# A change to a kernel

A Trainium2 kernel in raw Bass. Each change is traced through the code before it is run; then its result is given, and at the end why.

## The inputs

From the reference program:

~~~python
kernel_name = 'mk_flamingo_gated_d1_seqx_r8_9073a9'
~~~

The reference program's inputs, by name, type and shape:

~~~text
x: float32 [32, 64, 512]
ctx_4096: float32 [32, 64, 512]
g_xattn: float32 [1]
g_ffn: float32 [1]
L0_xattn_Wq: float32 [4096, 512]
L0_xattn_Wk: float32 [1024, 512]
L0_xattn_Wv: float32 [1024, 512]
L0_xattn_Wd: float32 [512, 4096]
L0_ffn_gate_w: float32 [1792, 512]
L0_ffn_gate_su: float32 [1792, 4]
L0_ffn_gate_sv: float32 [4, 512]
L0_ffn_up_w: float32 [1792, 512]
L0_ffn_up_su: float32 [1792, 4]
L0_ffn_up_sv: float32 [4, 512]
L0_ffn_down_w: float32 [512, 1792]
L0_ffn_down_su: float32 [512, 4]
L0_ffn_down_sv: float32 [4, 1792]
~~~

## The kernel

This version passes the check below. Parts that the changes do not touch are left out, as marked.

~~~python
from contextlib import ExitStack
import concourse.bass as bass
from concourse import mybir
F32 = mybir.dt.float32
F32R = mybir.dt.float32r
ALU = mybir.AluOpType
ACT = mybir.ActivationFunctionType
AX = mybir.AxisListType
ds = bass.ds
P = 128
B, S, D = 32, 64, 512
T = B * S
TT = T // P
KC = D // P
HKV, G, DK = 8, 4, 128
C = 256
NCH = T // C
CB = C // S
CT = C // P
NU = HKV * NCH
NORM = NU - NCH + 3
I = 1792
NJ = I // P
NP = 3 * NJ
FC = 512
NFC = T // FC
FT = FC // P
NIG = NJ // 2
R = 4
SCALE = float(DK) ** -0.5
MASKED = -3.0e38
EPS = 1e-5
def bass_flamingo_gated_block(nc, x, ctx_t, g_xattn, g_ffn, w1, wq, wd, wf, sf_l, sf_r, out):
    with ExitStack() as es:
        def sb(name, shape, dt=F32, stack=es):
            return stack.enter_context(nc.sbuf_tensor(name, shape, dt))
        def sem(name):
            return es.enter_context(nc.semaphore(name))
        kd = nc.dram_tensor("k_scratch", [HKV, NCH, P, C], F32).ap()
        vd = nc.dram_tensor("v_scratch", [HKV, NCH, P, CT, DK], F32).ap()
        ed = nc.dram_tensor("ffn_eff_scratch", [NP, P, D], F32).ap()
# ... lines 42 to 56 left out
        X = sb("X", [P, TT, D])
# ... lines 58 to 67 left out
            c_hi = [sb(f"c_hi{p}", [P, KC, C], F32R, one) for p in range(2)]
            c_lo = [sb(f"c_lo{p}", [P, KC, C], F32R, one) for p in range(2)]
            k_st = sb("k_st", [P, HKV, C], F32, one)
            v_st = sb("v_st", [P, 2, 4, CT, DK], F32, one)
        with ExitStack() as two:
            wq_hi = sb("wq_hi", [P, G, KC, DK], F32R, two)
            wq_lo = sb("wq_lo", [P, G, KC, DK], F32R, two)
            wq_raw = sb("wq_raw", [P, G, KC, DK], F32, two)
            k_sb = sb("k_sb", [P, C], F32, two)
            v_raw = sb("v_raw", [P, 2, CT, DK], F32, two)
            q_sb = sb("q_sb", [P, CB, G, S], F32, two)
            prob = sb("prob", [P, CB * G // 2, S], F32, two)
            wd_hi = sb("wd_hi", [P, 2, G, D], F32R, two)
            wd_lo = sb("wd_lo", [P, 2, G, D], F32R, two)
            wd_raw = sb("wd_raw", [P, G, D], F32, two)
            e_raw = sb("e_raw", [P, D], F32, two)
            e_eff = sb("e_eff", [P, D], F32, two)
            el_raw = sb("el_raw", [P, P], F32, two)
            er_raw = sb("er_raw", [P, D], F32, two)
            el = sb("el", [P, P], F32R, two)
            er = sb("er", [P, D], F32R, two)
            pt_hh = sb("pt_hh", [P, 2, CT, G * S], F32R, two)
            pt_lo = sb("pt_lo", [P, CT, G * S], F32R, two)
            v_hl = sb("v_hl", [P, 2, CT, DK], F32R, two)
            o_hi = sb("o_hi", [P, G, C], F32R, two)
            o_lo = sb("o_lo", [P, G, C], F32R, two)
        with ExitStack() as three:
            d_hi = [sb(f"d_hi{t}", [P, FC], F32R, three) for t in range(2)]
            d_lo = [sb(f"d_lo{t}", [P, FC], F32R, three) for t in range(2)]
            s_sb = [sb(f"s_sb{t}", [P, FC], F32, three) for t in range(2)]
            d_sb = [sb(f"d_sb{t}", [P, FC], F32, three) for t in range(2)]
            sb("over_attention", [P, 4, D], F32, three)
            sb("over_k_v_q_prob", [P, 9, C], F32, three)
            gu_hi = [sb(f"gu_hi{t}", [P, 2, KC, P], F32R, three) for t in range(2)]
            sb("over_wd_hi1", [P, G, D], F32, three)
            gu_lo = [sb(f"gu_lo{t}", [P, 2, KC, P], F32R, three) for t in range(2)]
            sb("over_wd_lo1", [P, G, D], F32, three)
            dn_hi = [sb(f"dn_hi{t}", [P, D], F32R, three) for t in range(2)]
            dn_lo = [sb(f"dn_lo{t}", [P, D], F32R, three) for t in range(2)]
            f_raw = [sb(f"f_raw{t}", [P, 3, D], F32, three) for t in range(1)]
            sb("over_attention_2", [P, 38, P], F32, three)
            f_raw.append(sb("f_raw1", [P, 3, D], F32, three))
        bank = [es.enter_context(nc.psum_tensor(f"bank{i}", [P, 512], F32)) for i in range(8)]
        d_x = sem("d_x")
        d_g = sem("d_g")
        W1_PARTS = [(0, 1), (1, 2)] + [(n, n + 2) for n in range(2, HKV + 2 * KC, 2)]
        d_w1 = [sem(f"d_w1_{n}") for n in range(len(W1_PARTS))]
        d_c0, a_c0, v_c0 = sem("d_c0"), sem("a_c0"), sem("v_c0")
        d_c = sem("d_c")
        d_ko = [sem(f"d_ko{n}") for n in range(4)]
        d_vo = [sem(f"d_vo{n}") for n in range(2)]
        d_k, d_v, d_wq, d_wd = sem("d_k"), sem("d_v"), sem("d_wq"), sem("d_wd")
# ... lines 120 to 127 left out
        a_tanh, a_w1, a_chi, a_k, a_xt = sem("a_tanh"), sem("a_w1"), sem("a_chi"), sem("a_k"), sem("a_xt")
        v_wk, v_wvh, v_wv, v_v = sem("v_wk"), sem("v_wvh"), sem("v_wv"), sem("v_v")
        v_bn, v_ln, v_eps, v_xn, v_xt = sem("v_bn"), sem("v_ln"), sem("v_eps"), sem("v_xn"), sem("v_xt")
        p_k, p_v, p_xt = sem("p_k"), sem("p_v"), sem("p_xt")
        p_q, p_s, p_pt, p_o, p_y, p_e = sem("p_q"), sem("p_s"), sem("p_pt"), sem("p_o"), sem("p_y"), sem("p_e")
        a_q, a_exp, a_pt, a_o, a_wq, a_wd = (sem("a_q"), sem("a_exp"), sem("a_pt"), sem("a_o"), sem("a_wq"),
                                             sem("a_wd"))
        v_add, v_max, v_sub, v_sum, v_inv, v_p = (sem("v_add"), sem("v_max"), sem("v_sub"), sem("v_sum"),
                                                  sem("v_inv"), sem("v_p"))
        v_o, v_y, v_e, v_lr = sem("v_o"), sem("v_y"), sem("v_e"), sem("v_lr")
        a_v, v_vl, v_pt = sem("a_v"), sem("v_vl"), sem("v_pt")
        p_g = [sem(f"p_g{t}") for t in range(2)]
        p_d, p_yf = sem("p_d"), sem("p_yf")
        a_s, a_d = sem("a_s"), sem("a_d")
        a_f = [sem(f"a_f{t}") for t in range(2)]
        v_m, v_d, v_yf = sem("v_m"), sem("v_d"), sem("v_yf")
        def w1_loaded(eng, n):
            eng.wait_ge(d_w1[n // 2 + 1 if n else 0], 16)
        def d_used(eng, u, t):
            eng.wait_ge(p_d if t == 0 else p_yf, u if t == 0 else FT * u)
        def f32(ap):
            return ap.bitcast(F32)
        def three_pass(eng, to, pairs, waits=()):
            terms = [t for (ah, al), (bh, bl) in pairs for t in ((ah, bh), (ah, bl), (al, bh))]
            for n, (a, b) in enumerate(terms):
                for pair, semaphore, value in waits:
                    if n == 3 * pair:
                        eng.wait_ge(semaphore, value)
                last = eng.matmul(to, a, b, start=(n == 0), stop=(n == len(terms) - 1))
            return last
        def ln_stats(v, tile, m):
            if not (isinstance(m, int) and m == 0):
                v.wait_ge(v_xn, 2 * m)
            for p in range(2):
                v.bn_stats(bn[:, p, :], X[:, ds(tile + p, 1), :].rearrange("p a d -> p (a d)")).then_inc(v_bn, 1)
            v.wait_ge(v_bn, 2 * m + 2)
            v.tensor_tensor(mean[:, :], bn[:, :, 1], bn[:, :, 4], ALU.add).then_inc(v_ln, 1)
            v.tensor_tensor(half_gap[:, :], bn[:, :, 1], bn[:, :, 4], ALU.subtract).then_inc(v_ln, 1)
            v.tensor_tensor(veps[:, :], bn[:, :, 2], bn[:, :, 5], ALU.add).then_inc(v_ln, 1)
            v.wait_ge(v_ln, 6 * m + 3)
            v.tensor_scalar(mean[:, :], mean[:, :], 0.5, None, ALU.mult).then_inc(v_ln, 1)
            v.scalar_tensor_tensor(half_gap[:, :], half_gap[:, :], 0.25, half_gap[:, :], ALU.mult,
                                   ALU.mult).then_inc(v_ln, 1)
            v.tensor_scalar(veps[:, :], veps[:, :], 1.0 / D, EPS, ALU.mult, ALU.add).then_inc(v_ln, 1)
            v.wait_ge(v_ln, 6 * m + 6)
            v.tensor_tensor(veps[:, :], veps[:, :], half_gap[:, :], ALU.add).then_inc(v_eps, 1)
        def ln_pow(g, m):
            g.wait_ge(v_eps, m + 1)
            g.tensor_tensor(rstd[:, :], veps[:, :], neg_half[:, :], ALU.pow).then_inc(g_pow, 1)
        def ln_apply(v, tile, m):
            if not (isinstance(m, int) and m == 0):
                v.wait_ge(p_xt, 2 * m)
            v.wait_ge(g_pow, m + 1)
            for p in range(2):
                v.tensor_scalar(xn[:, p, :], X[:, ds(tile + p, 1), :].rearrange("p a d -> p (a d)"),
                                mean[:, p:p + 1], rstd[:, p:p + 1], ALU.subtract, ALU.mult).then_inc(v_xn, 1)
        def ln_transpose(t, n, p, bk, lag):
            if not (isinstance(n, int) and n < lag):
                t.wait_ge(v_xt, n - lag + 1)
            t.wait_ge(v_xn, n + 1)
            for k in range(KC):
                last = t.transpose(bk[:, k * P:(k + 1) * P], xn[:, p, k * P:(k + 1) * P], ident[:, :])
            last.then_inc(p_xt, 1)
        def ln_hi(a, tile, n, bk):
            a.wait_ge(p_xt, n + 1)
            a.activation(xt_hi[:, :, ds(tile * P, P)], bk[:, :].rearrange("p (k t) -> p k t", k=KC),
                         ACT.Copy).then_inc(a_xt, 1)
        def ln_lo(v, tile, n, bk):
            v.wait_ge(a_xt, n + 1)
            v.tensor_tensor(xt_lo[:, :, ds(tile * P, P)], bk[:, :].rearrange("p (k t) -> p k t", k=KC),
                            f32(xt_hi[:, :, ds(tile * P, P)]), ALU.subtract).then_inc(v_xt, 1)
        block = es.enter_context(nc.Block())
        @block.sync
        def _(sp):
            def load_c(c):
                sp.wait_ge(a_chi, c)
                sp.wait_ge(c_split, c)
                sp.dma_start(c_raw[:, :, :], ctx_t[ds(c, 1)].rearrange("a p k t -> (a p) k t")).then_inc(d_c, 16)
            def store_k(c):
                for n in range(4):
                    sp.wait_ge(a_k, 4 * c + n + 1)
                    sp.dma_start(kd.rearrange("h c p t -> c p h t")[ds(c, 1)].rearrange("a p h t -> (a p) h t")
                                 [:, 2 * n:2 * n + 2, :],
                                 k_st[:, 2 * n:2 * n + 2, :]).then_inc(d_ko[n], 16)
            def store_v(c):
                for n in range(2):
                    sp.wait_ge(v_v, 4 * c + 2 * n + 2)
                    sp.dma_start(vd.rearrange("h c p t d -> c p h (t d)")[ds(c, 1)]
                                 .rearrange("a p h n -> (a p) h n")[:, 4 * n:4 * n + 4, :],
                                 v_st[:, n, :, :, :].rearrange("p h t d -> p h (t d)")).then_inc(d_vo[n], 16)
            def load_w1(part):
                i, j = W1_PARTS[part]
                sp.dma_start(w1_raw[:, i:j, :], w1[i:j].rearrange("n p d -> p n d")).then_inc(d_w1[part], 16)
# ... lines 221 to 236 left out
                load_c(c + 2)
                store_k(c)
                store_v(c)
            store_k(NCH - 2)
            store_v(NCH - 2)
            def load_k(u):
                sp.dma_start(k_sb[:, :], kd.rearrange("h c p t -> (h c) p t")[ds(u, 1)]
                             .rearrange("a p t -> (a p) t")).then_inc(d_k, 16)
            def load_v(u):
                for copy in range(2):
                    sp.dma_start(v_raw[copy * S:(copy + 1) * S, :, :, :].rearrange("p b t d -> p b (t d)"),
                                 vd.rearrange("h c (b p) t d -> (h c) p b (t d)", b=2)[ds(u, 1)]
                                 .rearrange("a p b n -> (a p) b n")).then_inc(d_v, 16)
            def load_e(m):
                sp.dma_start(e_raw[:, :], wf[ds(m, 1)].rearrange("a p d -> (a p) d")).then_inc(d_e, 16)
            def load_lr(m):
                sp.dma_start(el_raw[:, :], sf_l[ds(m, 1)].rearrange("a p d -> (a p) d")).then_inc(d_lr, 16)
                sp.dma_start(er_raw[:, :], sf_r[ds(m, 1)].rearrange("a p d -> (a p) d")).then_inc(d_lr, 16)
            for n in range(4):
                sp.wait_ge(d_ko[n], 16 * (NCH - 1))
            for n in range(2):
                sp.wait_ge(d_vo[n], 16 * (NCH - 1))
            sp.wait_ge(p_k, 4 * NCH)
            load_k(0)
            load_v(0)
            store_k(NCH - 1)
            store_v(NCH - 1)
            sp.wait_ge(p_v, 4 * NCH)
            load_lr(0)
            load_e(0)
            def unit_dmas(i, e_now, e_next):
                sp.wait_ge(v_vl, 2 * i + 2)
                load_v(i + 1)
                sp.wait_ge(p_s, i + 1)
                load_k(i + 1)
                if e_next:
                    sp.wait_ge(v_lr, 5 * i + 5)
                    load_lr(i + 1)
                if e_now:
                    sp.wait_ge(v_e, i + 1)
                    sp.dma_start(ed[ds(i, 1)].rearrange("a p d -> (a p) d"), e_eff[:, :]).then_inc(d_eo, 16)
                if e_next:
                    load_e(i + 1)
            for n in range(4):
                sp.wait_ge(d_ko[n], 16 * NCH)
            for n in range(2):
                sp.wait_ge(d_vo[n], 16 * NCH)
            with sp.Fori(0, NP - 1) as i:
                unit_dmas(i, True, True)
            unit_dmas(NP - 1, True, False)
            def load_f(ig, t):
                sp.dma_start(f_raw[t][:, :, :], ed.rearrange("(j n) p d -> j p n d", n=3)[ds(2 * ig + t, 1)]
                             .rearrange("a p n d -> (a p) n d")).then_inc(d_f[t], 16)
            sp.wait_ge(d_eo, 16 * NP)
            for t in range(2):
                load_f(0, t)
            with sp.Fori(NP, NU - 1) as i:
                unit_dmas(i, False, False)
            with sp.Fori(1, NIG) as ig:
                for t in range(2):
                    sp.wait_ge(g_f[t], 3 * ig)
                    load_f(ig, t)
            with sp.Fori(0, NFC - 1) as c:
                sp.wait_ge(v_yf, FT * ((NIG - 1) * NFC + c + 1))
                sp.dma_start(out[ds(FT * c, FT)].rearrange("n p d -> p n d"),
                             X[:, ds(FT * c, FT), :]).then_inc(d_out, 16)
            for n in range(TT - FT, TT):
                sp.wait_ge(v_yf, FT * (NIG - 1) * NFC + n + 1)
# ... lines 305 to 307 left out
        def _(pe):
            pe.wait_ge(g_const, 6)
            def keys(c, p, first):
# ... lines 311 to 313 left out
                for h in range(HKV):
# ... lines 315 to 323 left out
                    if h % 2:
                        last.then_inc(p_k, 1)
            def values(c, p, first):
                for n in range(4):
                    half, t = n // 2, n % 2
                    if first and t == 0:
                        pe.wait_ge(v_wv, 4 * (half + 1))
                    if not (first and n < 2):
                        pe.wait_ge(v_v, 4 * c + n - 1)
                    three_pass(pe, bank[2 + t][:, :],
                               [((c_hi[p][:, k, t * P:(t + 1) * P], c_lo[p][:, k, t * P:(t + 1) * P]),
                                 (wv_hi[:, half, k, :], wv_lo[:, half, k, :])) for k in range(KC)]).then_inc(p_v, 1)
            def transposes(m):
                for p in range(2):
                    ln_transpose(pe, 2 * m + p, p, bank[4 + p], 2)
# ... lines 339 to 342 left out
            def chunk(c, q):
                keys(c, q, False)
                transposes(c - 2)
                values(c, q, False)
# ... lines 347 to 351 left out
            def queries(u):
                at = ds((u % NCH) * C, C)
                if isinstance(u, int):
                    pe.wait_ge(a_xt, 2 * u + 2)
                    pe.wait_ge(v_xt, 2 * u + 2)
                for e in range(G):
                    if e % 2 == 0 and not (isinstance(u, int) and u == 0):
                        pe.wait_ge(a_q, 2 * u + e // 2 - 1)
                    pe.wait_ge(g_wq, 4 * (u // NCH) + e + 1)
                    last = three_pass(pe, bank[e // 2][:, (e % 2) * C:(e % 2 + 1) * C],
                                      [((wq_hi[:, e, k, :], wq_lo[:, e, k, :]), (xt_hi[:, k, at], xt_lo[:, k, at]))
                                       for k in range(KC)])
                    if e % 2:
                        last.then_inc(p_q, 1)
            def effective(m):
                pe.wait_ge(v_lr, 5 * m + 5)
                if not (isinstance(m, int) and m == 0):
                    pe.wait_ge(v_e, m)
                pe.matmul(bank[3][:, :], el[:, :], er[:, :], start=True, stop=True).then_inc(p_e, 1)
            def prob_transposes(u):
                pe.wait_ge(v_p, u + 1)
                for s in range(4):
                    last = pe.transpose(bank[2][:, s * P:(s + 1) * P],
                                        prob[:, 2 * s:2 * s + 2, :].rearrange("p b k -> p (b k)"), ident[:, :])
                last.then_inc(p_pt, 1)
            def output(u, t):
                if t == 0:
                    pe.wait_ge(a_o, 2 * u + 2)
                    pe.wait_ge(v_o, 2 * u + 2)
                    pe.wait_ge(g_wd, 4 * (u // NCH) + 4)
                par = (u // NCH) % 2
                if not (isinstance(u, int) and u == 0):
                    pe.wait_ge(v_y, 2 * u + t - 1)
                three_pass(pe, bank[6 + t][:, :],
                           [((o_hi[:, e, t * P:(t + 1) * P], o_lo[:, e, t * P:(t + 1) * P]),
                             (wd_hi[:, ds(par, 1), e, :].rearrange("p a d -> p (a d)"),
                              wd_lo[:, ds(par, 1), e, :].rearrange("p a d -> p (a d)"))) for e in range(G)]
                           ).then_inc(p_y, 1)
            def weighted_values(u):
                pe.wait_ge(a_pt, 4 * u + 4)
                pe.wait_ge(v_pt, 2 * u + 2)
                pe.wait_ge(v_vl, 2 * u + 2)
                if not (isinstance(u, int) and u == 0):
                    pe.wait_ge(v_o, 2 * u)
                for t in range(CT):
                    for b in range(2):
                        pe.matmul(bank[4 + b][:, t * 256:(t + 1) * 256], v_hl[:, b, t, :], pt_hh[:, b, t, :],
                                  start=True, stop=False)
                    for b in range(2):
                        last = pe.matmul(bank[4 + b][:, t * 256:(t + 1) * 256], v_hl[b * S:(b + 1) * S, b, t, :],
                                         pt_lo[b * S:(b + 1) * S, t, :], start=False, stop=True)
                last.then_inc(p_o, 1)
            def scores(u):
                pe.wait_ge(a_q, 2 * u + 2)
                pe.wait_ge(d_k, 16 * (u + 1))
                if not (isinstance(u, int) and u == 0):
                    pe.wait_ge(v_pt, 2 * u)
                for t in range(CT):
                    for e in range(2):
                        for b in range(2):
                            n = (t * 2 + e) * 2 + b
                            cb = 2 * t + b
                            last = pe.matmul(bank[2][:, n * S:(n + 1) * S],
                                             q_sb[:, cb, 2 * e:2 * e + 2, :].rearrange("p e s -> p (e s)"),
                                             k_sb[:, cb * S:(cb + 1) * S], start=True, stop=True)
                last.then_inc(p_s, 1)
            def gate_or_up(ig, c, t, n):
                u = NFC * ig + c
                if isinstance(ig, int) and ig == 0:
                    pe.wait_ge(a_xt, TT + FT * (c + 1))
                    pe.wait_ge(v_xt, TT + FT * (c + 1))
                pe.wait_ge(g_f[t], 3 * ig + 2)
                if not (isinstance(u, int) and u == 0):
                    pe.wait_ge(v_m, 2 * u + t - 1)
                at = ds(c * FC, FC)
                return three_pass(pe, bank[2 * t + n][:, :],
                                  [((gu_hi[t][:, n, k, :], gu_lo[t][:, n, k, :]), (xt_hi[:, k, at], xt_lo[:, k, at]))
                                   for k in range(KC)])
            def gate_up(ig, c, t):
                gate_or_up(ig, c, t, 0)
                gate_or_up(ig, c, t, 1).then_inc(p_g[t], 1)
            def step(i, with_e=False, norm_of=None):
                if isinstance(i, int) and i == NU:
                    pe.wait_ge(a_q, 2 * NU)
                    gate_up(0, 0, 0)
                elif not (isinstance(i, int) and i == 2):
                    queries(i)
                output(i - 2, 0)
                if norm_of is not None:
                    ln_transpose(pe, 2 * norm_of + TT, 0, bank[3], 1)
                prob_transposes(i - 1)
                output(i - 2, 1)
                if norm_of is not None:
                    ln_transpose(pe, 2 * norm_of + TT + 1, 1, bank[3], 1)
                if with_e:
                    effective(i - 1)
                weighted_values(i - 1)
                if not (isinstance(i, int) and i >= NU):
                    scores(i)
            pe.wait_ge(a_k, 4 * NCH)
            queries(0)
            transposes(NCH - 2)
            pe.wait_ge(v_v, 4 * NCH)
            scores(0)
            queries(1)
            transposes(NCH - 1)
            prob_transposes(0)
            queries(2)
            effective(0)
            weighted_values(0)
            scores(1)
            step(2, True)
            pe.wait_ge(a_xt, TT)
            pe.wait_ge(v_xt, TT)
            with pe.Fori(3, NP + 1) as i:
                step(i, True)
            with pe.Fori(NP + 1, NORM) as i:
                step(i)
            with pe.Fori(NORM, NU) as i:
                step(i, norm_of=i - NORM)
            step(NU, norm_of=NU - NORM)
            pe.wait_ge(v_pt, 2 * NU)
            gate_or_up(0, 0, 1, 0)
            for t in range(CT):
                output(NU - 1, t)
                ln_transpose(pe, 2 * TT - 4 + t, t, bank[3], 1)
            gate_up(0, 1, 0)
            pe.wait_ge(v_o, 2 * NU)
            transposes(TT - 1)
            pe.wait_ge(v_xt, 2 * TT - 2)
            gate_or_up(0, 0, 1, 1).then_inc(p_g[1], 1)
            def down(ig, c, t):
# ... lines 484 to 486 left out
                for n in range(FT):
# ... lines 488 to 492 left out
                    if t == 1:
                        last.then_inc(p_yf, 1)
                if t == 0:
                    last.then_inc(p_d, 1)
            pe.wait_ge(v_y, 2 * NU)
            pe.wait_ge(v_xt, 2 * TT)
            down(0, 0, 0)
            down(0, 0, 1)
# ... lines 501 to 519 left out
        def _(a):
            def chi(c, p):
                a.wait_ge(d_c, 16 * (c + 1))
                if not (isinstance(c, int) and c < 2):
                    a.wait_ge(p_v, 4 * (c - 1))
                a.activation(c_hi[p][:, :, :], c_raw[:, :, :], ACT.Copy).then_inc(a_chi, 1)
            def keys_out(c, first):
                for n in range(4):
                    a.wait_ge(p_k, 4 * c + n + 1)
                    if not first:
                        a.wait_ge(d_ko[n], 16 * c)
                    a.activation(k_st[:, 2 * n:2 * n + 2, :],
                                 bank[n % 2][:, :].rearrange("p (h t) -> p h t", h=2), ACT.Copy).then_inc(a_k, 1)
            a.wait_ge(d_c0, 16)
            a.activation(c_hi[0][:, :2, :], c_raw[:, :2, :], ACT.Copy).then_inc(a_c0, 1)
            for n in range(HKV):
                if n == 1:
                    a.wait_ge(d_c, 16)
                    a.activation(c_hi[0][:, 2:, :], c_raw[:, 2:, :], ACT.Copy).then_inc(a_chi, 1)
                w1_loaded(a, n)
                a.activation(wk_hi[:, n, :, :].rearrange("p k d -> p (k d)"), w1_raw[:, n, :],
                             ACT.Copy).then_inc(a_w1, 1)
            chi(1, 1)
            keys_out(0, True)
# ... lines 544 to 547 left out
            def norm_hi(m):
                for p in range(2):
                    ln_hi(a, 2 * m + p, 2 * m + p, bank[4 + p])
            def chunk(c, q, last):
                if not last:
                    chi(c + 1, 1 - q)
                keys_out(c, False)
                norm_hi(c - 2)
# ... lines 556 to 562 left out
            def split_queries(h):
                a.wait_ge(d_wq, 16 * (h + 1))
                if not (isinstance(h, int) and h == 0):
                    a.wait_ge(p_q, 2 * NCH * h)
                for e in range(G):
                    a.activation(wq_hi[:, e, :, :].rearrange("p k d -> p (k d)"),
                                 wq_raw[:, e, :, :].rearrange("p k d -> p (k d)"), ACT.Copy).then_inc(a_wq, 1)
            def split_output(h):
                a.wait_ge(d_wd, 16 * (h + 1))
                for e in range(G):
                    a.activation(wd_hi[:, ds(h % 2, 1), e, :].rearrange("p a d -> p (a d)"), wd_raw[:, e, :],
                                 ACT.Copy).then_inc(a_wd, 1)
            def queries_out(u):
                if not (isinstance(u, int) and u == 0):
                    a.wait_ge(p_s, u)
                for n in range(2):
                    a.wait_ge(p_q, 2 * u + n + 1)
                    a.activation(q_sb[:, :, 2 * n:2 * n + 2, :].rearrange("p b e s -> p e b s"),
                                 bank[n][:, :].rearrange("p (e b s) -> p e b s", e=2, b=CB),
                                 ACT.Copy).then_inc(a_q, 1)
            def exponentials(u):
                a.wait_ge(v_sub, u + 1)
                a.activation(prob[:, :, :], prob[:, :, :], ACT.Exp, scale=SCALE).then_inc(a_exp, 1)
            def probs_hi(u):
                a.wait_ge(p_pt, u + 1)
                if not (isinstance(u, int) and u == 0):
                    a.wait_ge(p_o, u)
                for b in range(2):
                    a.activation(pt_hh[b * S:(b + 1) * S, b, :, :].rearrange("p t k -> p (t k)"),
                                 bank[2][b * S:(b + 1) * S, :], ACT.Copy).then_inc(a_pt, 1)
                for b in range(2):
                    a.wait_ge(a_pt, 4 * u + b + 1)
                    a.activation(pt_hh[(1 - b) * S:(2 - b) * S, b, :, :], f32(pt_hh[b * S:(b + 1) * S, b, :, :]),
                                 ACT.Copy).then_inc(a_pt, 1)
            def values_hi(u):
                a.wait_ge(d_v, 32 * (u + 1))
                if not (isinstance(u, int) and u == 0):
                    a.wait_ge(p_o, u)
                a.activation(v_hl[:, :, :, :], v_raw[:, :, :, :], ACT.Copy).then_inc(a_v, 1)
            def out_hi(u):
                if not (isinstance(u, int) and u == 0):
                    a.wait_ge(p_y, 2 * u)
                a.wait_ge(p_o, u + 1)
                for b in range(2):
                    a.activation(o_hi[:, :, :].rearrange("p e (t b s) -> p b t e s", t=CT, b=2)[:, b],
                                 bank[4 + b][:, :].rearrange("p (t e s) -> p t e s", t=CT, e=G),
                                 ACT.Copy).then_inc(a_o, 1)
            def split_gu(ig, t):
                a.wait_ge(d_f[t], 16 * (ig + 1))
                if not (isinstance(ig, int) and ig == 0):
                    a.wait_ge(p_g[t], NFC * ig)
                for n in range(2):
                    a.activation(gu_hi[t][:, n, :, :].rearrange("p k d -> p (k d)"), f_raw[t][:, n, :],
                                 ACT.Copy).then_inc(a_f[t], 1)
            def split_dn(ig, t):
                if not (isinstance(ig, int) and ig == 0):
                    d_used(a, NFC * ig, t)
                a.activation(dn_hi[t][:, :], f_raw[t][:, 2, :], ACT.Copy).then_inc(a_f[t], 1)
            def silu_and_hi(u, t):
                a.wait_ge(p_g[t], u + 1)
                if not (isinstance(u, int) and u == 0):
                    a.wait_ge(v_m, 2 * u + t - 1)
                a.activation(s_sb[t][:, :], bank[2 * t][:, :], ACT.Silu).then_inc(a_s, 1)
                a.wait_ge(v_m, 2 * u + t + 1)
                if not (isinstance(u, int) and u == 0):
                    d_used(a, u, t)
                a.activation(d_hi[t][:, :], d_sb[t][:, :], ACT.Copy).then_inc(a_d, 1)
            a.wait_ge(p_k, 4 * NCH)
            split_queries(0)
            queries_out(0)
            norm_hi(NCH - 2)
            exponentials(0)
            queries_out(1)
            norm_hi(NCH - 1)
            for n in range(4):
                a.wait_ge(d_ko[n], 16 * NCH)
            for n in range(2):
                a.wait_ge(d_vo[n], 16 * NCH)
            values_hi(0)
            def step(q, norm_of=None, norm_before=True):
                probs_hi(q - 2)
                if isinstance(q, int) and q == 2:
                    split_output(0)
                if norm_of is not None and norm_before:
                    ln_hi(a, 2 * norm_of - 1, 2 * norm_of - 1 + TT, bank[3])
                out_hi(q - 2)
                if not (isinstance(q, int) and q > NU):
                    values_hi(q - 1)
                    exponentials(q - 1)
                if not (isinstance(q, int) and q >= NU):
                    queries_out(q)
                if isinstance(q, int) and q > NU:
                    silu_and_hi(0, 0)
                if norm_of is not None:
                    ln_hi(a, 2 * norm_of, 2 * norm_of + TT, bank[3])
            step(2)
            with a.Fori(3, NCH) as c:
# ... lines 660 to 682 left out
            ln_hi(a, TT - 3, 2 * TT - 3, bank[3])
            def group(ig, first, last):
                for c in (0, None, NFC - 1):
                    if c is None:
# ... lines 687 to 699 left out
            def norm_hi_last():
                for p in range(2):
                    ln_hi(a, TT - 2 + p, 2 * TT - 2 + p, bank[4 + p])
# ... lines 703 to 707 left out
        def _(v):
# ... lines 709 to 711 left out
            def c0_lo(half):
                at = slice(2 * half, 2 * half + 2)
                v.wait_ge(a_chi if half else a_c0, 1)
                v.tensor_tensor(c_lo[0][:, at, :], c_raw[:, at, :], f32(c_hi[0][:, at, :]),
                                ALU.subtract).then_inc(c_split if half else v_c0, 1)
            c0_lo(0)
            for n in range(HKV):
# ... lines 719 to 721 left out
                v.tensor_tensor(wk_lo[:, n, :, :].rearrange("p k d -> p (k d)"), w1_raw[:, n, :],
                                f32(wk_hi[:, n, :, :]).rearrange("p k d -> p (k d)"),
                                ALU.subtract).then_inc(v_wk, 1)
            for n in range(2 * KC):
                half, k = n // KC, n % KC
# ... lines 727 to 729 left out
                v.tensor_tensor(wv_lo[:, half, k, :], w1_raw[:, HKV + n, :], f32(wv_hi[:, half, k, :]),
                                ALU.subtract).then_inc(v_wv, 1)
            def values_out(c, first):
                for n in range(4):
                    half, t = n // 2, n % 2
                    v.wait_ge(p_v, 4 * c + n + 1)
                    if not first:
                        v.wait_ge(d_vo[half], 16 * c)
                    v.tensor_copy(v_st[:, half, :, t, :], bank[2 + t][:, :].rearrange("p (h d) -> p h d", h=4))\
                     .then_inc(v_v, 1)
            def norm(tile, m):
                ln_stats(v, tile, m)
                ln_apply(v, tile, m)
            def norm_lo(m):
                for p in range(2):
                    ln_lo(v, 2 * m + p, 2 * m + p, bank[4 + p])
# ... lines 746 to 756 left out
            def masked_minus_max(u):
# ... lines 758 to 766 left out
                v.tensor_tensor(prob[:, :, :], prob[:, :, :],
                                row_max[:, :].rearrange("p (n o) -> p n o", o=1).broadcast_to(rows),
                                ALU.subtract).then_inc(v_sub, 1)
            def normalised(u):
                v.wait_ge(a_exp, u + 1)
                v.tensor_reduce(row_sum[:, :], prob[:, :, :], AX.X, ALU.add).then_inc(v_sum, 1)
                v.wait_ge(v_sum, u + 1)
                v.reciprocal(row_inv[:, :], row_sum[:, :]).then_inc(v_inv, 1)
                v.wait_ge(v_inv, u + 1)
                v.tensor_tensor(prob[:, :, :], prob[:, :, :],
                                row_inv[:, :].rearrange("p (n o) -> p n o", o=1).broadcast_to(rows),
                                ALU.mult).then_inc(v_p, 1)
            def effective(m):
                v.wait_ge(p_e, m + 1)
                v.wait_ge(d_e, 16 * (m + 1))
                if not (isinstance(m, int) and m == 0):
                    v.wait_ge(d_eo, 16 * m)
                v.tensor_tensor(e_eff[:, :], bank[3][:, :], e_raw[:, :], ALU.mult).then_inc(v_e, 1)
            def split_lr(m):
                v.wait_ge(d_lr, 32 * (m + 1))
                if not (isinstance(m, int) and m == 0):
                    v.wait_ge(p_e, m)
                v.tensor_copy(el[:, :], el_raw[:, :]).then_inc(v_lr, 1)
                v.tensor_copy(er[:, :], er_raw[:, :]).then_inc(v_lr, 1)
                v.wait_ge(v_lr, 5 * m + 2)
                for to, raw, at in ((el, el_raw, slice(64, 128)), (er, er_raw, slice(32, 64)),
                                    (er, er_raw, slice(96, 128))):
                    v.tensor_tensor(to[at, :], raw[at, :], f32(to[at, :]), ALU.subtract).then_inc(v_lr, 1)
            def probs_lo(u):
                if not (isinstance(u, int) and u == 0):
                    v.wait_ge(p_o, u)
                for b in range(2):
                    v.wait_ge(a_pt, 4 * u + b + 1)
                    at = slice(b * S, (b + 1) * S)
                    v.tensor_tensor(pt_lo[at, :, :].rearrange("p t k -> p (t k)"), bank[2][at, :],
                                    f32(pt_hh[at, b, :, :]).rearrange("p t k -> p (t k)"),
                                    ALU.subtract).then_inc(v_pt, 1)
            def values_lo(u):
                v.wait_ge(a_v, u + 1)
                for b in range(2):
                    at = slice((1 - b) * S, (2 - b) * S)
                    v.tensor_tensor(v_hl[at, b, :, :], v_raw[at, b, :, :], f32(v_hl[at, b, :, :]),
                                    ALU.subtract).then_inc(v_vl, 1)
            def out_lo(u):
                if not (isinstance(u, int) and u == 0):
                    v.wait_ge(p_y, 2 * u)
                for b in range(2):
                    v.wait_ge(a_o, 2 * u + b + 1)
                    part = [o[:, :, :].rearrange("p e (t b s) -> p b t e s", t=CT, b=2)[:, b] for o in (o_lo, o_hi)]
                    v.tensor_tensor(part[0], bank[4 + b][:, :].rearrange("p (t e s) -> p t e s", t=CT, e=G),
                                    f32(part[1]), ALU.subtract).then_inc(v_o, 1)
            def add_to_x(u, t):
                v.wait_ge(p_y, 2 * u + t + 1)
                at = X[:, ds(CT * (u % NCH) + t, 1), :].rearrange("p a d -> p (a d)")
                v.scalar_tensor_tensor(at, bank[6 + t][:, :], tg[:, 0:1], at, ALU.mult, ALU.add).then_inc(v_y, 1)
            def step(i, with_e=False, norm_of=None, stats_of=None):
                masked_minus_max(i - 1)
                if norm_of is not None:
                    ln_apply(v, 2 * norm_of, norm_of + NCH)
                normalised(i - 1)
                if with_e:
                    split_lr(i - 1)
                add_to_x(i - 2, 0)
                if norm_of is not None:
                    ln_lo(v, 2 * norm_of, 2 * norm_of + TT, bank[3])
                probs_lo(i - 1)
                add_to_x(i - 2, 1)
                if with_e:
                    effective(i - 1)
                if norm_of is not None:
                    ln_lo(v, 2 * norm_of + 1, 2 * norm_of + 1 + TT, bank[3])
                out_lo(i - 1)
                if not (isinstance(i, int) and i >= NU):
                    values_lo(i)
                if stats_of is not None:
                    v.wait_ge(v_y, 2 * (i - 1))
                    ln_stats(v, 2 * stats_of, stats_of + NCH)
            v.wait_ge(a_tanh, 1)
            masked_minus_max(0)
            ln_apply(v, 2 * (NCH - 1), NCH - 1)
            normalised(0)
            split_lr(0)
            norm_lo(NCH - 1)
            values_lo(0)
            probs_lo(0)
            effective(0)
            out_lo(0)
            values_lo(1)
            with v.Fori(2, NP + 1) as i:
                step(i, True)
            with v.Fori(NP + 1, NORM - 1) as i:
                step(i)
            step(NORM - 1, stats_of=0)
            with v.Fori(NORM, NU) as i:
                step(i, norm_of=i - NORM, stats_of=i - NORM + 1)
            step(NU, norm_of=NU - NORM, stats_of=NU - NORM + 1)
            def product(u, t):
                first = isinstance(u, int) and u == 0
                v.wait_ge(a_s, 2 * u + t + 1)
                if not first:
                    v.wait_ge(v_d, 2 * u + t - 1)
                v.tensor_tensor(d_sb[t][:, :], bank[2 * t + 1][:, :], s_sb[t][:, :], ALU.mult).then_inc(v_m, 1)
                v.wait_ge(a_d, 2 * u + t + 1)
                if not first:
                    d_used(v, u, t)
                v.tensor_tensor(d_lo[t][:, :], d_sb[t][:, :], f32(d_hi[t][:, :]), ALU.subtract).then_inc(v_d, 1)
            def add_ffn(u):
                for n in range(FT):
                    v.wait_ge(p_yf, FT * u + n + 1)
                    at = X[:, ds(FT * (u % NFC) + n, 1), :].rearrange("p a d -> p (a d)")
                    v.scalar_tensor_tensor(at, bank[4 + n][:, :], tg[:, 1:2], at, ALU.mult, ALU.add).then_inc(v_yf, 1)
            ln_apply(v, TT - 4, 2 * NCH - 2)
            product(0, 0)
            for t in range(2):
                add_to_x(NU - 1, t)
                ln_lo(v, TT - 4 + t, 2 * TT - 4 + t, bank[3])
            v.wait_ge(v_y, 2 * NU)
            norm(TT - 2, 2 * NCH - 1)
            for p in range(2):
# ... lines 886 to 893 left out
        def _(g):
# ... lines 895 to 902 left out
            def clo(c, p):
                g.wait_ge(a_chi, c + 1)
                g.tensor_tensor(c_lo[p][:, :, :], c_raw[:, :, :], f32(c_hi[p][:, :, :]),
                                ALU.subtract).then_inc(c_split, 1)
            clo(1, 1)
            clo(2, 0)
# ... lines 909 to 915 left out
            def load_queries(h):
                g.dma_start(wq_raw[:, :, :, :].rearrange("p e k d -> p (e k d)"),
                            wq[ds(h, 1)].rearrange("a p n -> (a p) n")).then_inc(d_wq, 16)
            def load_output(h):
                g.dma_start(wd_raw[:, :, :].rearrange("p e d -> p (e d)"),
                            wd[ds(h, 1)].rearrange("a p n -> (a p) n")).then_inc(d_wd, 16)
            def queries_lo(h):
                for e in range(G):
                    g.wait_ge(a_wq, 4 * h + e + 1)
                    g.tensor_tensor(wq_lo[:, e, :, :], wq_raw[:, e, :, :], f32(wq_hi[:, e, :, :]),
                                    ALU.subtract).then_inc(g_wq, 1)
            def output_lo(h):
                for e in range(G):
                    g.wait_ge(a_wd, 4 * h + e + 1)
                    g.tensor_tensor(wd_lo[:, ds(h % 2, 1), e, :].rearrange("p a d -> p (a d)"), wd_raw[:, e, :],
                                    f32(wd_hi[:, ds(h % 2, 1), e, :]).rearrange("p a d -> p (a d)"),
                                    ALU.subtract).then_inc(g_wd, 1)
# ... lines 933 to 948 left out
            def ffn_lo(ig):
                for t in range(2):
                    for n in range(2):
                        g.wait_ge(a_f[t], 3 * ig + n + 1)
                        g.tensor_tensor(gu_lo[t][:, n, :, :].rearrange("p k d -> p (k d)"), f_raw[t][:, n, :],
                                        f32(gu_hi[t][:, n, :, :]).rearrange("p k d -> p (k d)"),
                                        ALU.subtract).then_inc(g_f[t], 1)
                for t in range(2):
                    g.wait_ge(a_f[t], 3 * ig + 3)
                    g.tensor_tensor(dn_lo[t][:, :], f_raw[t][:, 2, :], f32(dn_hi[t][:, :]),
                                    ALU.subtract).then_inc(g_f[t], 1)
# ... lines 960 to 964 left out
def kernel(**inputs):
# ... lines 966 to 995 left out
    args = [nc.dram_tensor(f"in_{k}", v.shape, F32, kind="ExternalInput").ap() for k, v in arrays.items()]
    out = nc.dram_tensor("out", [TT, P, D], F32, kind="ExternalOutput").ap()
# ... lines 998 to 1001 left out
~~~

## The check

Each version is built for the chip and then run in the instruction-level simulator with its race detector on. The run must end, and the outputs must be finite and agree with the reference within bounds. A version can fail by a data race, a semaphore race, a deadlock, NaN or inf, wrong values, a read of memory that it has not written, or a refusal by the build. The simulator fills memory that was never written with NaN and refuses most reads of bytes that still belong to an earlier tile. The race detector takes semaphore waits and drains, with what follows from them, as order. Queue order serves between TensorE's matmuls and transposes, except in the row-tile case below; on another engine it does not order a compute instruction's write after an earlier compute instruction's read, whatever the distance. It also counts as data races, when nothing orders them, two engines on one PSUM bank and 32-partition quadrant, reads included; two matmuls from different row tiles of one tiling mode into one bank and quadrant; and two Pool instructions in which different Q7 cores both read or both write the same 16 partitions, the cores being counted from each operand's start partition. A wait on an engine's compute instruction covers its earlier compute instructions. Most reads of SBUF or PSUM bytes last written under another tensor's name are refused, padding included.

## Change 1, to the kernel above

~~~diff
--- before.py
+++ after.py
@@ -74,7 +74,7 @@
             wq_lo = sb("wq_lo", [P, G, KC, DK], F32R, two)
             wq_raw = sb("wq_raw", [P, G, KC, DK], F32, two)
             k_sb = sb("k_sb", [P, C], F32, two)
-            v_raw = sb("v_raw", [P, 2, CT, DK], F32, two)
+            v_sb = sb("v_sb", [P, CT, DK], F32, two)
             q_sb = sb("q_sb", [P, CB, G, S], F32, two)
             prob = sb("prob", [P, CB * G // 2, S], F32, two)
             wd_hi = sb("wd_hi", [P, 2, G, D], F32R, two)
@@ -86,9 +86,7 @@
             er_raw = sb("er_raw", [P, D], F32, two)
             el = sb("el", [P, P], F32R, two)
             er = sb("er", [P, D], F32R, two)
-            pt_hh = sb("pt_hh", [P, 2, CT, G * S], F32R, two)
-            pt_lo = sb("pt_lo", [P, CT, G * S], F32R, two)
-            v_hl = sb("v_hl", [P, 2, CT, DK], F32R, two)
+            pt = sb("pt", [P, CT, G * S], F32, two)
             o_hi = sb("o_hi", [P, G, C], F32R, two)
             o_lo = sb("o_lo", [P, G, C], F32R, two)
         with ExitStack() as three:
@@ -97,7 +95,7 @@
             s_sb = [sb(f"s_sb{t}", [P, FC], F32, three) for t in range(2)]
             d_sb = [sb(f"d_sb{t}", [P, FC], F32, three) for t in range(2)]
             sb("over_attention", [P, 4, D], F32, three)
-            sb("over_k_v_q_prob", [P, 9, C], F32, three)
+            sb("over_k_v_q_prob", [P, 8, C], F32, three)
             gu_hi = [sb(f"gu_hi{t}", [P, 2, KC, P], F32R, three) for t in range(2)]
             sb("over_wd_hi1", [P, G, D], F32, three)
             gu_lo = [sb(f"gu_lo{t}", [P, 2, KC, P], F32R, three) for t in range(2)]
@@ -105,7 +103,7 @@
             dn_hi = [sb(f"dn_hi{t}", [P, D], F32R, three) for t in range(2)]
             dn_lo = [sb(f"dn_lo{t}", [P, D], F32R, three) for t in range(2)]
             f_raw = [sb(f"f_raw{t}", [P, 3, D], F32, three) for t in range(1)]
-            sb("over_attention_2", [P, 38, P], F32, three)
+            sb("over_attention_2", [P, 30, P], F32, three)
             f_raw.append(sb("f_raw1", [P, 3, D], F32, three))
         bank = [es.enter_context(nc.psum_tensor(f"bank{i}", [P, 512], F32)) for i in range(8)]
         d_x = sem("d_x")
@@ -135,7 +133,6 @@
         v_add, v_max, v_sub, v_sum, v_inv, v_p = (sem("v_add"), sem("v_max"), sem("v_sub"), sem("v_sum"),
                                                   sem("v_inv"), sem("v_p"))
         v_o, v_y, v_e, v_lr = sem("v_o"), sem("v_y"), sem("v_e"), sem("v_lr")
-        a_v, v_vl, v_pt = sem("a_v"), sem("v_vl"), sem("v_pt")
         p_g = [sem(f"p_g{t}") for t in range(2)]
         p_d, p_yf = sem("p_d"), sem("p_yf")
         a_s, a_d = sem("a_s"), sem("a_d")
@@ -243,10 +240,9 @@
                 sp.dma_start(k_sb[:, :], kd.rearrange("h c p t -> (h c) p t")[ds(u, 1)]
                              .rearrange("a p t -> (a p) t")).then_inc(d_k, 16)
             def load_v(u):
-                for copy in range(2):
-                    sp.dma_start(v_raw[copy * S:(copy + 1) * S, :, :, :].rearrange("p b t d -> p b (t d)"),
-                                 vd.rearrange("h c (b p) t d -> (h c) p b (t d)", b=2)[ds(u, 1)]
-                                 .rearrange("a p b n -> (a p) b n")).then_inc(d_v, 16)
+                sp.dma_start(v_sb[:, :, :].rearrange("p t d -> p (t d)"),
+                             vd.rearrange("h c p t d -> (h c) p (t d)")[ds(u, 1)]
+                             .rearrange("a p n -> (a p) n")).then_inc(d_v, 16)
             def load_e(m):
                 sp.dma_start(e_raw[:, :], wf[ds(m, 1)].rearrange("a p d -> (a p) d")).then_inc(d_e, 16)
             def load_lr(m):
@@ -265,10 +261,11 @@
             load_lr(0)
             load_e(0)
             def unit_dmas(i, e_now, e_next):
-                sp.wait_ge(v_vl, 2 * i + 2)
-                load_v(i + 1)
                 sp.wait_ge(p_s, i + 1)
                 load_k(i + 1)
+                if not (isinstance(i, int) and i == 0):
+                    sp.wait_ge(p_o, i)
+                    load_v(i)
                 if e_next:
                     sp.wait_ge(v_lr, 5 * i + 5)
                     load_lr(i + 1)
@@ -281,7 +278,8 @@
                 sp.wait_ge(d_ko[n], 16 * NCH)
             for n in range(2):
                 sp.wait_ge(d_vo[n], 16 * NCH)
-            with sp.Fori(0, NP - 1) as i:
+            unit_dmas(0, True, True)
+            with sp.Fori(1, NP - 1) as i:
                 unit_dmas(i, True, True)
             unit_dmas(NP - 1, True, False)
             def load_f(ig, t):
@@ -292,6 +290,8 @@
                 load_f(0, t)
             with sp.Fori(NP, NU - 1) as i:
                 unit_dmas(i, False, False)
+            sp.wait_ge(p_o, NU - 1)
+            load_v(NU - 1)
             with sp.Fori(1, NIG) as ig:
                 for t in range(2):
                     sp.wait_ge(g_f[t], 3 * ig)
@@ -388,24 +388,21 @@
                               wd_lo[:, ds(par, 1), e, :].rearrange("p a d -> p (a d)"))) for e in range(G)]
                            ).then_inc(p_y, 1)
             def weighted_values(u):
-                pe.wait_ge(a_pt, 4 * u + 4)
-                pe.wait_ge(v_pt, 2 * u + 2)
-                pe.wait_ge(v_vl, 2 * u + 2)
+                pe.wait_ge(a_pt, u + 1)
+                pe.wait_ge(d_v, 16 * (u + 1))
                 if not (isinstance(u, int) and u == 0):
                     pe.wait_ge(v_o, 2 * u)
                 for t in range(CT):
                     for b in range(2):
-                        pe.matmul(bank[4 + b][:, t * 256:(t + 1) * 256], v_hl[:, b, t, :], pt_hh[:, b, t, :],
-                                  start=True, stop=False)
-                    for b in range(2):
-                        last = pe.matmul(bank[4 + b][:, t * 256:(t + 1) * 256], v_hl[b * S:(b + 1) * S, b, t, :],
-                                         pt_lo[b * S:(b + 1) * S, t, :], start=False, stop=True)
+                        at = slice(b * S, (b + 1) * S)
+                        last = pe.matmul(bank[4 + b][:, t * 256:(t + 1) * 256], v_sb[at, t, :], pt[at, t, :],
+                                         start=True, stop=True)
                 last.then_inc(p_o, 1)
             def scores(u):
                 pe.wait_ge(a_q, 2 * u + 2)
                 pe.wait_ge(d_k, 16 * (u + 1))
                 if not (isinstance(u, int) and u == 0):
-                    pe.wait_ge(v_pt, 2 * u)
+                    pe.wait_ge(a_pt, u)
                 for t in range(CT):
                     for e in range(2):
                         for b in range(2):
@@ -458,11 +455,11 @@
             prob_transposes(0)
             queries(2)
             effective(0)
+            pe.wait_ge(a_xt, TT)
+            pe.wait_ge(v_xt, TT)
             weighted_values(0)
             scores(1)
             step(2, True)
-            pe.wait_ge(a_xt, TT)
-            pe.wait_ge(v_xt, TT)
             with pe.Fori(3, NP + 1) as i:
                 step(i, True)
             with pe.Fori(NP + 1, NORM) as i:
@@ -470,7 +467,7 @@
             with pe.Fori(NORM, NU) as i:
                 step(i, norm_of=i - NORM)
             step(NU, norm_of=NU - NORM)
-            pe.wait_ge(v_pt, 2 * NU)
+            pe.wait_ge(a_pt, NU)
             gate_or_up(0, 0, 1, 0)
             for t in range(CT):
                 output(NU - 1, t)
@@ -587,18 +584,7 @@
                 a.wait_ge(p_pt, u + 1)
                 if not (isinstance(u, int) and u == 0):
                     a.wait_ge(p_o, u)
-                for b in range(2):
-                    a.activation(pt_hh[b * S:(b + 1) * S, b, :, :].rearrange("p t k -> p (t k)"),
-                                 bank[2][b * S:(b + 1) * S, :], ACT.Copy).then_inc(a_pt, 1)
-                for b in range(2):
-                    a.wait_ge(a_pt, 4 * u + b + 1)
-                    a.activation(pt_hh[(1 - b) * S:(2 - b) * S, b, :, :], f32(pt_hh[b * S:(b + 1) * S, b, :, :]),
-                                 ACT.Copy).then_inc(a_pt, 1)
-            def values_hi(u):
-                a.wait_ge(d_v, 32 * (u + 1))
-                if not (isinstance(u, int) and u == 0):
-                    a.wait_ge(p_o, u)
-                a.activation(v_hl[:, :, :, :], v_raw[:, :, :, :], ACT.Copy).then_inc(a_v, 1)
+                a.activation(pt[:, :, :].rearrange("p t k -> p (t k)"), bank[2][:, :], ACT.Copy).then_inc(a_pt, 1)
             def out_hi(u):
                 if not (isinstance(u, int) and u == 0):
                     a.wait_ge(p_y, 2 * u)
@@ -638,7 +624,6 @@
                 a.wait_ge(d_ko[n], 16 * NCH)
             for n in range(2):
                 a.wait_ge(d_vo[n], 16 * NCH)
-            values_hi(0)
             def step(q, norm_of=None, norm_before=True):
                 probs_hi(q - 2)
                 if isinstance(q, int) and q == 2:
@@ -647,7 +632,6 @@
                     ln_hi(a, 2 * norm_of - 1, 2 * norm_of - 1 + TT, bank[3])
                 out_hi(q - 2)
                 if not (isinstance(q, int) and q > NU):
-                    values_hi(q - 1)
                     exponentials(q - 1)
                 if not (isinstance(q, int) and q >= NU):
                     queries_out(q)
@@ -792,21 +776,6 @@
                 for to, raw, at in ((el, el_raw, slice(64, 128)), (er, er_raw, slice(32, 64)),
                                     (er, er_raw, slice(96, 128))):
                     v.tensor_tensor(to[at, :], raw[at, :], f32(to[at, :]), ALU.subtract).then_inc(v_lr, 1)
-            def probs_lo(u):
-                if not (isinstance(u, int) and u == 0):
-                    v.wait_ge(p_o, u)
-                for b in range(2):
-                    v.wait_ge(a_pt, 4 * u + b + 1)
-                    at = slice(b * S, (b + 1) * S)
-                    v.tensor_tensor(pt_lo[at, :, :].rearrange("p t k -> p (t k)"), bank[2][at, :],
-                                    f32(pt_hh[at, b, :, :]).rearrange("p t k -> p (t k)"),
-                                    ALU.subtract).then_inc(v_pt, 1)
-            def values_lo(u):
-                v.wait_ge(a_v, u + 1)
-                for b in range(2):
-                    at = slice((1 - b) * S, (2 - b) * S)
-                    v.tensor_tensor(v_hl[at, b, :, :], v_raw[at, b, :, :], f32(v_hl[at, b, :, :]),
-                                    ALU.subtract).then_inc(v_vl, 1)
             def out_lo(u):
                 if not (isinstance(u, int) and u == 0):
                     v.wait_ge(p_y, 2 * u)
@@ -829,15 +798,12 @@
                 add_to_x(i - 2, 0)
                 if norm_of is not None:
                     ln_lo(v, 2 * norm_of, 2 * norm_of + TT, bank[3])
-                probs_lo(i - 1)
                 add_to_x(i - 2, 1)
                 if with_e:
                     effective(i - 1)
                 if norm_of is not None:
                     ln_lo(v, 2 * norm_of + 1, 2 * norm_of + 1 + TT, bank[3])
                 out_lo(i - 1)
-                if not (isinstance(i, int) and i >= NU):
-                    values_lo(i)
                 if stats_of is not None:
                     v.wait_ge(v_y, 2 * (i - 1))
                     ln_stats(v, 2 * stats_of, stats_of + NCH)
@@ -847,11 +813,8 @@
             normalised(0)
             split_lr(0)
             norm_lo(NCH - 1)
-            values_lo(0)
-            probs_lo(0)
             effective(0)
             out_lo(0)
-            values_lo(1)
             with v.Fori(2, NP + 1) as i:
                 step(i, True)
             with v.Fori(NP + 1, NORM - 1) as i:
~~~

### Trace

1. The diff in order.
 - SBUF `two`: `v_raw` [2,CT,DK] becomes `v_sb` [CT,DK]. `pt_hh`, `pt_lo` and `v_hl` become `pt` [CT,G*S], F32.
 - SBUF `three`: `over_k_v_q_prob` goes from 9 to 8, `over_attention_2` from 38 to 30.
 - Semaphores `a_v`, `v_vl`, `v_pt` go.
 - sync: `load_v` is one DMA, +16 on `d_v`; `unit_dmas(i)` loads k(i+1), then v(i) behind `p_o >= i`; unit 0 is peeled; a final `load_v(NU - 1)`.
 - PE: `weighted_values` has four F32 matmuls on `v_sb`/`pt` into banks 4 and 5; `scores` waits on `a_pt`; the `a_xt`/`v_xt >= TT` waits move up; a tail wait becomes `a_pt, NU`.
 - ACT: `probs_hi` is one copy of bank 2; `values_hi` goes.
 - DVE: `probs_lo` and `values_lo` go.

2. Layout of `two`, bytes from its base. `wq_*` take 24576 and `k_sb` ends at 25600, unchanged. `v_sb` is 25600..26624, `q_sb` ..30720, `prob` ..32768, `wd_hi` ..49152, `wd_lo` ..65536, `wd_raw` ..73728, `e_raw` ..75776, `e_eff` ..77824, `el_raw` ..78336, `er_raw` ..80384, `el` ..80896, `er` ..82944, `pt` ..84992, `o_hi` ..89088, `o_lo` ..93184. The old end was 100352.

3. Does `three` still line up? d_hi, d_lo, s_sb and d_sb take 16384; `over_attention` reaches 24576; plus 8*1024 gives 32768, exactly `wd_hi`. gu_hi ends at 40960, the pad at 49152, gu_lo at 57344, the pad at 65536, dn at 73728, all on the intended owners. `f_raw0` is 73728..79872, over e_raw, e_eff, el_raw and part of er_raw, as before. Plus 30*512 = 15360 puts `f_raw1` at 95232..101376, beyond 93184. The 2048 bytes to spare are harmless, and no live attention tensor is hit. `f_raw0` is loaded after `d_eo >= 16*NP`, which follows `v_e = 42`, `p_e = 42` and `v_lr = 210`, so all its old readers are done.

4. Does the 1024-byte shift hit `one` while it lives? `v_sb` lies inside old `v_raw`, written behind the same waits. The first 1024 bytes of `q_sb` were `v_raw`, overwritten by DMA before `store_k(NCH - 1)`, so they cannot be `k_st` or `v_st`; ACT writes them after `p_k >= 32` and `p_q`, which cover the PE's earlier reads. `e_raw` now starts 1024 lower, and the last `store_v` is not awaited before `load_e(0)`. Printed code indexes w1_raw (16 rows of 2048 B), wk_hi/lo and wv_hi/lo (four times 16384), 98304 bytes in all; their declarations and `wd_raw`'s first load wait are in lines left out. `k_st` and `v_st` are declared after the four c tiles. Nothing printed shows an overlap.

5. Data layout. `bank[2]` after `prob_transposes` holds partition b*64+k, column t*256 + e*128 + .... The copy gives `pt[b*64+k, t, :]`. `vd` holds token t*128 + p, and p = b*64+k, so `v_sb[at, t, :]` is batch b of tile t. The contraction over 64 rows gives [128, 256] in `bank[4 + b]`, as `out_hi` expects. The hi/lo split is replaced by full F32 operands, so accuracy is not reduced.

6. Legality. Both operands are F32 and start at partition 0 or 64 together; N = 256 columns is 1024 bytes, half a bank. Row tile 0 writes only bank 4 and row tile 64 only bank 5, so two row tiles do not meet in one bank. Does the second `start=True` (t=1) harm t=0? The Trainium skill's PSUM page says such a matmul clears bits, not data, and nothing accumulates onto t=0 afterwards. Closed.

7. Trips of the v loads. `load_v(0)` gives d_v 16. Unit 0 loads k(1) only. Unit 1 waits p_s 2, loads k(2), waits p_o 1, loads v(1): d_v 32. Unit 20 waits p_o 20 and loads v(20). Units run 0, 1..40, 41, 42..62; then v(63) behind p_o 63. All 64 are loaded once, total 1024, and `weighted_values(63)` waits 1024. Does v(i) overwrite a tile in use? `p_o >= i` means `weighted_values(i-1)` has finished. Are two `d_v` increments ever in flight together? That p_o value itself required d_v >= 16*i, so the previous load is complete. This meets the DMA page's warning about two transfers sharing one semaphore.

8. Can this cycle? PE step(i+1) runs prob_transposes(i), effective(i), weighted_values(i), scores(i+1). Sync unit i needs only p_s = i+1 and p_o = i, both from PE step(i), before it issues k(i+1) and v(i). Its later v_lr = 5i+5 and v_e = i+1 come from DVE step(i+1), ahead of `out_lo(i)`; their inputs el/er(i) and e(i) were loaded by unit i-1. For i=0: scores(0) gives p_s 1, load_k(1) follows, effective(0) gives v_e 1, and weighted_values(0) has v(0). In the tail, v(63) precedes the load_f loop. No cycle.

9. Bank 2. `scores(u)` writes after `a_pt >= u`, that is after `probs_hi(u-1)`, now the only reader of transposed probabilities. DVE's read of scores(u) precedes v_p = u+1, which the next transpose awaits. The tail's `gate_or_up(0, 0, 1, 0)` writes bank 2 after a_pt = 64. `pt` is rewritten behind `p_o >= u` and read behind `a_pt >= u + 1`. Closed.

10. Banks 4 and 5. For u > 0, `v_o >= 2*u` covers DVE, and through DVE's `a_o` waits, ACT. For u=0 the old v_pt and v_vl waits also covered DVE's `norm_lo(7)`. Does that order vanish? The moved waits `a_xt >= 16` and `v_xt >= 16` now precede `weighted_values(0)`; norm_hi(7) and norm_lo(7) reach 16 without needing p_o. That closes it, with no deadlock.

11. Orders lost with the removed DVE work. row_max, row_sum and row_inv are rewritten after scores(u), which follows PE's v_p = u wait on the previous unit; if `masked_minus_max` waits p_s, as reading the scores requires, the chain holds, though its lines are partly left out. `a_exp`, `v_sum` and `v_inv` still carry the rest. `out_lo` waits on `a_o`, which implies p_o. `add_to_x` revisits a tile eight units later, ordered through PE's v_y waits. `q_sb` has p_s and `k_sb` has p_s. None of these used the removed waits alone.

12. DRAM: `load_v(0)` reads chunk 0 after d_vo >= 112; chunk 7 is first read by unit 7, after the retained d_vo >= 128 waits.

13. Weighing: the riskiest new access is the first write to banks 4 and 5 in `weighted_values(0)`, closed by the moved `pe.wait_ge(v_xt, TT)`; next is v(i)'s overwrite, closed by `sp.wait_ge(p_o, i)`. What remains is the unseen head of `one` and Pool's first `wd_raw` load. The forecast is a pass.

Verdict before the run: it passes the check (chance of passing: 90 in 100).

### Result

The version passed the check. It also gave the right result on a Trainium2 chip.

## Why change 1 passed

A near version failed with a data race:

~~~text
PsumBankConflict: PSUM bank conflict (core 0): PE WRITE(bank4) and the earlier DVE READ(bank4) both use PSUM bank 4, partitions 0-31, and nothing orders them: the earlier instruction is DVE instruction #174 and engine PE is only synchronized with DVE instructions through #173.
Prior Instruction I-4035 : DVE TensorTensor wait:S[a_xt]>=15 out=[dt.float32r@xt_lo_set+1792:[[8192, 128], [2048, 4], [1, 128]]] in=[dt.float32@bank4_set:[[512, 128], [1, 512]], dt.float32@xt_hi_set+1792:[[8192, 128], [2048, 4], [1, 128]]] op=AluOpType.subtract  update:S[v_xt]++1
[cut]
~~~

From that version to this one:

~~~diff
--- before.py
+++ after.py
@@ -456,9 +456,9 @@
             queries(2)
             effective(0)
+            pe.wait_ge(a_xt, TT)
+            pe.wait_ge(v_xt, TT)
             weighted_values(0)
             scores(1)
             step(2, True)
-            pe.wait_ge(a_xt, TT)
-            pe.wait_ge(v_xt, TT)
             with pe.Fori(3, NP + 1) as i:
                 step(i, True)
~~~

The easiest place to break was the first write to banks 4 and 5 in `weighted_values(0)`. `norm_hi(NCH - 1)` and `norm_lo(NCH - 1)` read the layer-norm transposes from those same banks just before.

The old kernel waited on `v_pt` and `v_vl`. DVE increments both after `norm_lo(NCH - 1)`, so they covered its bank reads. The change removes both waits. The remaining `pe.wait_ge(a_pt, u + 1)` covers ACT's `norm_hi`, but says nothing of DVE's later reads. For u = 0 there is no `v_o` wait either.

The near version shows the gap. DVE instruction #174, with `wait:S[a_xt]>=15`, reads bank4 and writes `xt_lo_set`: it is `ln_lo` for tile 14. PE was synchronized only through #173, likely the last `split_lr(0)` instruction, which `effective` awaits with `pe.wait_ge(v_lr, 5 * m + 5)`. The PE write is likely the first matmul of `weighted_values(0)` into `bank[4 + b]`.

Here `pe.wait_ge(v_xt, TT)` stands before that call. `v_xt` reaches 16 only after both `norm_lo(NCH - 1)` reads. They need no `p_o`, so no cycle forms.

The rule is the check's: two engines on one PSUM bank and 32-partition quadrant must be ordered. The Trainium skill's PSUM page calls such an overlap a hardware error.

The trace in hindsight. The forecast was right. Step 10 decided it: it saw that for u = 0 the removed `v_pt` and `v_vl` waits had also covered `norm_lo(7)`, and that the moved `v_xt >= 16` wait replaces them. The near run confirms this gap.

The byte sums of steps 2 and 3 recount to 93184, 95232 and 101376, and the load counts of step 7 to 64 loads and 1024.

Step 4 rested on left-out declarations and the unseen first `wd_raw` load; step 11 on a `p_s` wait in the partly left-out `masked_minus_max`. The pass settles these doubts for the checker. The correct chip result is separate evidence for the chip.

To carry over. When a change removes a stage together with its semaphore waits, list which earlier reads of the same PSUM bank those waits also covered, especially for the first unit, where the steady-state wait is skipped.
